# A change to a kernel

A Trainium2 kernel in raw Bass. Each change is traced through the code before it is run; then its result is given, and at the end why.

## The inputs

The reference program's inputs, by name, type and shape:

~~~text
x: float32 [6250, 128]
src: int32 [200000]
dst: int32 [200000]
edge_attr_64: float32 [200000, 64]
edge_type_8: int32 [200000]
edge_weight: float32 [200000]
L0_gnn_W: float32 [128, 128]
L0_gnn_b: float32 [128]
L1_gnn_node_proj_w: float32 [128, 128]
L1_gnn_node_proj_b: float32 [128]
L1_gnn_edge_W: float32 [2, 8, 128, 128]
L1_gnn_edge_b: float32 [2, 8, 128]
L1_gnn_gru_wih: float32 [2, 384, 128]
L1_gnn_gru_whh: float32 [2, 384, 128]
L1_gnn_gru_bih: float32 [2, 384]
L1_gnn_gru_bhh: float32 [2, 384]
L1_gnn_out_w: float32 [128, 128]
L1_gnn_out_b: float32 [128]
L2_gnn_W: float32 [8, 128, 16]
L2_gnn_a: float32 [8, 32, 1]
L2_gnn_ln_gamma: float32 [128]
L2_gnn_ln_beta: float32 [128]
L3_gnn_global_state: float32 [64]
L3_gnn_Wm1: float32 [128, 256]
L3_gnn_bm1: float32 [128]
L3_gnn_Wm2: float32 [128, 128]
L3_gnn_bm2: float32 [128]
L3_gnn_Wu1: float32 [128, 320]
L3_gnn_bu1: float32 [128]
L3_gnn_Wu2: float32 [128, 128]
L3_gnn_bu2: float32 [128]
L3_gnn_ln_g: float32 [128]
L3_gnn_ln_b: float32 [128]
~~~

## The kernel

This version passes the check below. Parts that the changes do not touch are left out, as marked.

~~~python
from contextlib import ExitStack
import concourse.bass as bass
from concourse import mybir
F32 = mybir.dt.float32
BF16 = mybir.dt.bfloat16
I32 = mybir.dt.int32
U8 = mybir.dt.uint8
U32 = mybir.dt.uint32
ALU = mybir.AluOpType
ACT = mybir.ActivationFunctionType
AX = mybir.AxisListType.X
ds = bass.ds
# ... lines 13 to 22 left out
GC = 14
GE = GC * P
NG = -(-E // GE)
# ... lines 26 to 30 left out
ED = 64
# ... lines 32 to 51 left out
NW = 39
# ... lines 53 to 66 left out
def build(nc, x, xT, src, dst, edge_type, edge_weight, edge_attr, wpack, mats, rowpack, colpack, out):
# ... lines 68 to 91 left out
    def sems(prefix, names):
        made = [nc.alloc_semaphore(name=f"{prefix}_{n}") for n in names.split()]
        in_stage.extend(made)
        return made
# ... lines 96 to 99 left out
    with ExitStack() as whole:
# ... lines 101 to 110 left out
        wt_late = sb(whole, "wt_late", [P, (NW - W_HEADS) * P])
# ... lines 112 to 128 left out
        S = sb(whole, "S", [P, NT, 2 * H])
# ... lines 130 to 144 left out
        def W(i, n=1):
            return wt_early[:, i * P:(i + n) * P] if i < W_HEADS else wt_late[:, (i - W_HEADS) * P:(i - W_HEADS + n) * P]
        with ExitStack() as ctx:
# ... lines 148 to 156 left out
            x_in, src_in, dst_in, typ_in, wgt_in, w_in, small_in, iotas, mini, minis, made, chain, rowed, stored = sems(
                "setup", "x_in src_in dst_in typ_in wgt_in w_in small_in iotas mini minis made chain rowed stored")
            with nc.Block() as block:
                @block.sync
                def _(sp):
# ... lines 162 to 171 left out
                    sp.dma_start(wt_late[:], wpack[:, W_HEADS * P:NW * P]).then_inc(w_in, 16)
# ... lines 173 to 256 left out
        with ExitStack() as ctx:
# ... lines 258 to 279 left out
            iotas, mins, turned, nwin, cums, sels, itp, table, stored, chain, lastm, lastt, tcol, trow = sems(
# ... lines 281 to 283 left out
            product, taken, split = sems("h", "product taken split")
# ... lines 285 to 403 left out
        with ExitStack() as ctx:
# ... lines 405 to 433 left out
            PS = ps(ctx, "prep_PS", [P, 8, 512])
            prefix, total = PS[:, 0, 0:BK], PS[:, 1, 0:BK]
            tps = PS[:, 2, 0:NT * 4].rearrange("p (t w) -> p t w", w=4)
            over_all = PS[0:1, 7, 0:1]
            placed = [PS[:, 3 + b, 0:5 * BK] for b in range(2)]
            dps = [PS[0:4, 5 + b, 0:P] for b in range(2)]
# ... lines 440 to 442 left out
            item_ready = sems("prep", " ".join(f"item_ready{s}" for s in range(SL)))
            zeroed, posted, hotd, hot_key, scaled, wdone, prefix_ready, prefix_free, hot_rank, place_ready, place_free = sems(
                "prep", "zeroed posted hotd hot_key scaled wdone prefix_ready prefix_free hot_rank place_ready place_free")
            product, done, chain, final, turned, dsq, rooted, tidy, hscaled, stored, listed, filled, copied, cleared, over_ready = sems(
                "prep", "product done chain final turned dsq rooted tidy hscaled stored listed filled copied cleared over_ready")
            totalled, slots_out, begun, taken = sems("prep", "totalled slots_out begun taken")
            fields_blank, recs_blank = sems("prep", "fields_blank recs_blank")
            KEY_STEPS, RANK_STEPS, ADD_STEPS = 5, 8, 2
            STEPS = KEY_STEPS + RANK_STEPS + ADD_STEPS
            with nc.Block() as block:
# ... lines 453 to 507 left out
                def _(act):
# ... lines 509 to 511 left out
                    with act.Fori(0, n) as i:
                        for s in range(SL):
# ... lines 514 to 517 left out
                            for c in range(GC):
                                for f in range(2):
                                    ins = act.activation(OJF[:, par, c, f, :], OJ[:, par, c, :], ACT.Copy,
                                                         scale=fld[:, par, f, c:c + 1])
                            ins.then_inc(scaled, 1)
                    for q in range(NTQ):
                        t0, t1 = q * TQ, min((q + 1) * TQ, NT)
                        act.wait_ge(filled, q + 1)
                        act.copy(TB[:, t0:t1].rearrange("j i f r -> j (i f r)"),
                                 PS[0:NT, 3 + q % 2 * 2:5 + q % 2 * 2].rearrange("p b n -> p (b n)")[:, 0:(t1 - t0) * 2 * P]
# ... lines 528 to 675 left out
                    V.memset(TB[:, NT:NTP], 0.0).then_inc(cleared, 1)
                    own.step(V.tensor_scalar(cntinv[:], deg[:, 1, :], 1.0, None, ALU.max))
                    own.step(V.reciprocal(cntinv[:], cntinv[:]))
                    own.step(V.tensor_scalar(has[:], deg[:, 1, :], 0.0, None, ALU.is_gt))
                    dve.wait_ge(totalled, 1)
                    own.step(V.tensor_scalar(flag[:], over_all, 0.0, None, ALU.is_gt))
                    own.step(V.tensor_scalar(tmore[:], turns_to[:, 0:NCH + 1], float(SL // FS), None, ALU.mult))
                    own.step(V.tensor_scalar(tmore[:], tmore[:], flag[:, 0:1], None, ALU.mult))
                    own.step(V.tensor_scalar(tmore[:, NCH:], tmore[:, NCH:], 1.0, None, ALU.max))
                    own.step(V.tensor_copy(turns_o[:], tmore[:]))
                @block.tensor
                def _(pe):
                    def ranks(i, s):
                        k, par = i * SL + s, s % 2
                        pe.wait_ge(item_ready[s], i * 16 + 16)
                        passed(pe, tick)
                        b0 = pe.value_load(itm[0:1, s, 3:4], min_val=0, max_val=(NT - 2) * NT)
                        pe.wait_ge(hot_key, k + 3)
                        pe.wait_ge(prefix_free, k + 1)
                        held = cnt[:, ds(b0, BK)]
                        pe.matmul(prefix, identb[:], held, start=True, stop=False)
                        for c in range(GC):
                            pe.matmul(prefix, trib[:], OJ[:, par, c, :], start=False, stop=c == GC - 1)
                        pe.matmul(total, identb[:], held, start=True, stop=False)
                        for c in range(GC):
                            mm = pe.matmul(total, onesb[:], OJ[:, par, c, :], start=False, stop=c == GC - 1)
                        mm.then_inc(prefix_ready, 1)
                    def place(k, s):
                        par = s % 2
                        pe.wait_ge(hot_rank, k + 2)
                        pe.wait_ge(scaled, k + 3)
                        pe.wait_ge(wdone, k + 3)
                        pe.wait_ge(place_free, k + 2)
                        for c in range(GC):
                            mm = pe.matmul(placed[par], OHr[:, par, c, :], OJF[:, par, c].rearrange("p f b -> p (f b)"),
                                           start=c == 0, stop=c == GC - 1)
                        mm.then_inc(place_ready, 1)
                    def degrees(k, s):
                        par = s % 2
                        pe.wait_ge(hotd, k + 3)
                        pe.wait_ge(done, k + 3)
                        for c in range(GC):
                            mm = pe.matmul(dps[par], wm[:, par, :, c], OHd[:, par, c, :], start=c == 0, stop=c == GC - 1)
                        mm.then_inc(product, 1)
                    pe.wait_ge(zeroed, 1)
                    pe.wait_ge(fields_blank, 1)
                    pe.matmul(prefix, zero[:], zero[:, 0:BK], start=True, stop=True)
                    pe.matmul(total, zero[:], zero[:, 0:BK], start=True, stop=True).then_inc(prefix_ready, 1)
                    pe.matmul(placed[0], zero[:], OJF[:, 0, 0].rearrange("p f b -> p (f b)"), start=True, stop=True
                              ).then_inc(place_ready, 1)
                    for b in range(2):
                        pe.matmul(dps[b], zero[:, 0:4], zero[:], start=True, stop=True).then_inc(product, 1)
                    n = pe.value_load(turns_to[0:1, NCH:NCH + 1], min_val=1, max_val=KCAP // SL)
                    with pe.Fori(0, n) as i:
                        for s in range(SL):
                            k = i * SL + s
                            ranks(i, s)
                            place(k - 1, (s - 1) % SL)
                            degrees(k, s)
                    place(n * SL - 1, SL - 1)
                    pe.wait_ge(final, 1)
                    for t in range(NT):
                        mm = pe.transpose(tps[:, t, :], acc[0:4, t * P:(t + 1) * P], ident[0:4, 0:4])
                    mm.then_inc(turned, 1)
                    for q in range(NTQ):
                        if q >= 2:
                            pe.wait_ge(copied, q - 1)
                        for i in range(q * TQ, min((q + 1) * TQ, NT)):
                            b, a = 3 + q % 2 * 2 + (i - q * TQ) // 2, (i - q * TQ) % 2 * 2 * P
                            for f in range(2):
                                mm = pe.matmul(PS[0:NT, b, a + f * P:a + f * P + P], RECS[:, f, i * NT:(i + 1) * NT], identb[:],
                                               start=True, stop=True)
                        mm.then_inc(filled, 1)
                    pe.wait_ge(over_ready, 1)
                    pe.matmul(over_all, nsum[:], ones[:, 0:1], start=True, stop=True).then_inc(totalled, 1)
        parts.close()
        def turns(eng, to, c, body):
            t0 = eng.value_load(to[0:1, ds(c, 1)], min_val=0, max_val=KCAP // SL)
            t1 = eng.value_load(to[0:1, ds(c + 1, 1)], min_val=0, max_val=KCAP // SL)
            with eng.If(t0 < t1):
# ... lines 756 to 761 stand in the diff
            with ExitStack() as ctx:
                ctx.callback(end_stage)
                G = sb(ctx, f"{name}_G", [P, sl, GC, D])
                OH = sb(ctx, f"{name}_OH", [P, 2, GC, P])
                idx = sb(ctx, f"{name}_idx", [P, NG * GC], I32)
                rid = sb(ctx, f"{name}_rid", [P, sl, GC], I32)
                nxt = sb(ctx, f"{name}_nxt", [1, sl, 4], I32)
                itm = sb(ctx, f"{name}_itm", [P, sl, 4], I32)
                hs = sl // 2
                PS = ps(ctx, f"{name}_PS", [P, 8, 512])
                wp = [PS[:, 6, 0:P], PS[:, 4, 0:P]]
                count = PS[:, 1:4:2, HW_:512] if weighted else PS[:, 5:8:2, HW_:512]
                OHf = OH[:].rearrange("p a c n -> p (a c n)")
                buf = [OHf[:, k * CW:(k + 1) * CW] for k in range(4)]
                st = sb(ctx, f"{name}_st", [P, 2 * TC])
                cuts = [0, GC] if rest else [0, 4, 8, 12, GC] if attr else list(range(GC + 1))
                steps = [range(a, b) for a, b in zip(cuts, cuts[1:])]
                gathered = [sems(name, " ".join(f"gathered{s}_{h}" for h in range(len(steps)))) for s in range(sl)]
                items_in = sems(name, "items_in0 items_in1")
                idx_in, nxt_in, picked, added, product, oh_ready, chain, rows_ready, acc_ready, done = sems(
                    name, "idx_in nxt_in picked added product oh_ready chain rows_ready acc_ready done")
                if rest:
                    dst2 = sb(ctx, f"{name}_dst2", [P, NG * GC], I32)
                    dsts_in, = sems(name, "dsts_in")
                if weighted:
                    wgt = sb(ctx, f"{name}_wgt", [P, NG * GC])
                if factored:
                    exs = sb(ctx, f"{name}_exs", [P, sl, GC * H])
                    ex_in = sems(name, " ".join(f"ex_in{s}" for s in range(sl)))
                dst_of = dst2 if rest else dstI
                if attr:
                    at_ = sb(ctx, f"{name}_at", [P, sl, GC // 2, P])
# ... lines 794 to 799 stand in the diff
                    def _(sp):
                        sp.dma_start(idx[:], index).then_inc(idx_in, 16)
                        if rest:
                            sp.dma_start(dst2[:], dst2p_d).then_inc(dsts_in, 16)
                        if weighted:
                            sp.dma_start(wgt[:], wgt_d).then_inc(dsts_in, 16)
                        n = sp.value_load(to[0:1, NCH:NCH + 1], min_val=1, max_val=KCAP // sl)
                        first_items = items_d[0:sl, :].rearrange("k f -> (k f)").unsqueeze(0)
                        sp.dma_start(nxt[:].rearrange("a k f -> a (k f)"), first_items).then_inc(nxt_in, 16)
                        with sp.Fori(0, n) as i:
                            sp.wait_ge(picked, i * sl + sl)
                            sp.dma_start(nxt[:].rearrange("a k f -> a (k f)"),
                                         items_d[ds(i * sl + sl, sl), :].rearrange("k f -> (k f)").unsqueeze(0)).then_inc(nxt_in, 16)
                            for s in range(sl):
                                k = i * sl + s
                                if s % hs == 0:
                                    sp.wait_ge(added, k + hs)
                                    sp.dma_start(itm[:, s:s + hs, :].rearrange("p k f -> p (k f)"),
                                                 items_d[ds(k, hs), :].rearrange("k f -> (k f)").unsqueeze(0).to_broadcast([P, hs * 4])
                                                 ).then_inc(items_in[s // hs], 16)
                                if factored:
                                    for a in range(2):
                                        sp.dma_start(exs[:, s, a * (GC * H // 2):(a + 1) * (GC * H // 2)],
                                                     exf_d[a][ds(k, 1)].rearrange("a p f -> (a p) f")).then_inc(ex_in[s], 16)
                                if attr:
                                    if s % hs == 0:
                                        sp.wait_ge(items_in[s // hs], i * 16 + 16)
                                        passed(sp, tick)
                                    g = sp.value_load(itm[0:1, s, 2:3], min_val=0, max_val=NG - 1)
                                    sp.dma_start(at_[:, s].rearrange("p q n -> p (q n)"),
                                                 edge_attr[ds(g, 1)].rearrange("a p n -> (a p) n")).then_inc(attr_in[s], 16)
                        run.sync(sp)
                    @block.scalar
                    def _(act):
                        def items(i):
                            for s in range(sl):
                                for h, cs in enumerate(steps):
# ... lines 837 to 842 stand in the diff
                            with act.Fori(1, NCH) as c:
                                run.scalar(act, c)
                            run.scalar_late(act, NCH - 1)
                        else:
# ... lines 847 to 852 stand in the diff
                        n = pool.value_load(to[0:1, NCH:NCH + 1], min_val=1, max_val=KCAP // sl)
                        with pool.Fori(0, n) as i:
                            for s in range(sl):
                                pool.wait_ge(picked, i * sl + s + 1)
                                pool.wait_ge(added, i * sl + s + 1)
                                passed(pool, tick)
                                for h, cs in enumerate(steps):
                                    for c in cs:
                                        pool.indirect_dma_start(
                                            G[:, s, c, :], None, table,
                                            bass.IndirectOffsetOnAxis(ap=rid[:, s, c:c + 1].bitcast(U32), axis=0)
                                        ).then_inc(gathered[s][h], 16)
                    @block.vector
                    def _(dve):
                        dve.sem_inc(added, sl)
                        V.tensor_copy(count, iota_row[:].rearrange("p (a n) -> p a n", a=2)).then_inc(chain, 1)
                        first = 1
                        if not rest:
                            V.memset(acc[:], 0.0).then_inc(chain, 1)
                            first = 2
                        dve.wait_ge(chain, first)
                        if rest:
                            dve.wait_ge(dsts_in, 32 if weighted else 16)
                        def pick(s):
                            g_ = dve.value_load(nxt[0:1, s, 2:3], min_val=0, max_val=NG - 1)
                            V.tensor_copy(rid[:, s], idx[:, ds(g_ * GC, GC)]).then_inc(picked, 1)
                        dve.wait_ge(idx_in, 16)
                        dve.wait_ge(nxt_in, 16)
                        for s in range(sl):
                            pick(s)
                        def items(i):
                            own = Chain(dve, chain)
                            own.base = i * sl + first
                            g = [None] * sl
                            def one_hot(s):
                                dve.wait_ge(items_in[s // hs], i * 16 + 16)
                                passed(dve, tick)
                                g[s] = dve.value_load(itm[0:1, s, 2:3], min_val=0, max_val=NG - 1)
                                for a in range(2):
                                    oh = V.scalar_tensor_tensor(
                                        out=OH[:, s % 2, :, a * HP:(a + 1) * HP], in0=over(dst_of[:, ds(g[s] * GC, GC)], HP),
                                        scalar=itm[:, s, 0:1], in1=rows(count[:, a, :], GC), op0=ALU.subtract, op1=ALU.is_equal)
                                if weighted:
                                    own.step(oh)
                                    oh = V.tensor_tensor(out=OH[:, s % 2], in0=OH[:, s % 2],
                                                         in1=over(wgt[:, ds(g[s] * GC, GC)], P), op=ALU.mult)
                                oh.then_inc(oh_ready, 1)
                            def own_part(s, h=0):
                                if factored:
                                    dve.wait_ge(gathered[s][0], i * 16 * GC + 16 * GC)
                                    dve.wait_ge(ex_in[s], i * 32 + 32)
                                    V.tensor_tensor(out=G[:, s].rearrange("p c (h j) -> p (c h) j", h=H),
                                                    in0=G[:, s].rearrange("p c (h j) -> p (c h) j", h=H),
                                                    in1=over(exs[:, s], HD),
                                                    op=ALU.mult).then_inc(rows_ready, 1)
                                if attr:
                                    cs = steps[h]
                                    dve.wait_ge(gathered[s][h], i * 16 * len(cs) + 16 * len(cs))
                                    dve.wait_ge(ep_ready, (i * sl + s) * len(steps) + h + 1)
                                    ga = G[:, s, cs.start:cs.stop].rearrange("p (q a) f -> p q (a f)", a=2)
                                    V.tensor_tensor(out=ga, in0=ga, in1=ep[:, cs.start // 2:cs.stop // 2], op=ALU.add
                                                    ).then_inc(summed, 1)
                            dve.wait_ge(nxt_in, i * 16 + 32)
                            one_hot(0)
                            for h in range(len(steps) if attr else 1):
                                own_part(0, h)
                            for s in range(sl):
                                k = i * sl + s
                                if s + 1 < sl:
                                    one_hot(s + 1)
                                    own_part(s + 1)
                                col = dve.value_load(itm[0:1, s, 1:2], min_val=0, max_val=N - 1)
                                dve.wait_ge(product, k + 1)
                                dve.wait_ge(added, k + sl)
                                V.tensor_tensor(out=acc[:, ds(col, P)], in0=acc[:, ds(col, P)], in1=wp[s % 2],
                                                op=ALU.add).then_inc(added, 1)
                                passed(dve, tick)
                                pick(s)
                                if attr and s + 1 < sl:
                                    for h in range(1, len(steps)):
                                        own_part(s + 1, h)
                        def chunk(c, end):
                            turns(dve, to, c, items)
                            t1 = dve.value_load(to[0:1, ds(c + 1, 1)], min_val=0, max_val=KCAP // sl)
                            dve.wait_ge(added, t1 * sl + sl)
                            dve.sem_inc(acc_ready, 1)
                            end(dve, c)
                            dve.wait_ge(done, c + 1)
                        if rest:
                            chunk(0, run.vector_front)
                            with dve.Fori(1, NCH) as c:
                                chunk(c, run.vector)
                            run.vector_late(dve, NCH - 1)
                        else:
                            with dve.Fori(0, NCH) as c:
                                chunk(c, run.vector)
                    @block.tensor
                    def _(pe):
                        def items(i):
                            def attr_product(j):
                                s, h = j // len(steps), j % len(steps)
                                if h == 0:
                                    pe.wait_ge(attr_in[s], i * 16 + 16)
                                for q in range(steps[h].start // 2, steps[h].stop // 2):
                                    mm = pe.matmul(ep[:, q, :], at_[:, s, q, :], W(W_M1E, 2), start=True, stop=True)
                                mm.then_inc(ep_ready, 1)
                            if attr:
                                for j in range(AHEAD):
                                    attr_product(j)
                            for s in range(sl):
                                k = i * sl + s
                                for h, cs in enumerate(steps):
                                    j = s * len(steps) + h
                                    if attr and j + AHEAD < sl * len(steps):
                                        if j:
                                            pe.wait_ge(summed, i * sl * len(steps) + j)
                                        attr_product(j + AHEAD)
                                    if attr:
                                        pe.wait_ge(rows_ready, i * sl * len(steps) + j + 1)
                                    else:
                                        pe.wait_ge(gathered[s][h], i * 16 * len(cs) + 16 * len(cs))
                                    if h == 0:
                                        pe.wait_ge(oh_ready, k + 1)
# ... lines 976 to 984 stand in the diff
                            end(pe, c)
                            pe.wait_ge(done, c + 1)
                        if rest:
                            for c in range(NCH):
                                chunk(c, run.tensor if c else run.tensor_front)
                            run.tensor_late(pe, NCH - 1)
                        else:
                            with pe.Fori(0, NCH) as c:
                                chunk(c, run.tensor)
        def block_pass(name, recd=None):
            gcn = name == "gcn"
            with ExitStack() as ctx:
                ctx.callback(end_stage)
                H3 = sb(ctx, f"{name}_H3", [P, 3, NB], BF16)
                if gcn:
                    recw = sb(ctx, f"{name}_recw", [P, NTP * NT])
                    rowsb = HB[:].bitcast(BF16).rearrange("p (a n) -> p a n", a=2)
                    recd = RECS[:, 1, :]
                else:
                    rowsb = sb(ctx, f"{name}_rows", [P, 2, NB], BF16)
                    exr = sb(ctx, f"{name}_exr", [P, 2, NT, H])
                hsT = sb(ctx, f"{name}_hsT", [P, 2, HU[-1], P], BF16)
                hd = sb(ctx, f"{name}_hd", [P, 2, HU[-1], P])
                msg = sb(ctx, f"{name}_msg", [P, 2, HU[-1], P])
                GP = ps(ctx, f"{name}_GP", [P, 8, 512])
                gp = [GP[:, 3 * b:3 * b + 3].rearrange("p a n -> p (a n)").rearrange("p (b n) -> p b n", n=P) for b in range(2)]
                accp, odd = GP[:, 6, 0:P], GP[:, 7, 0:P]
                U = len(HU)
                W2 = 2 * U
                first_of = [sum(HU[:u]) for u in range(U)]
                rows_in = sems(name, "rows_in0 rows_in1")
                ex_in = sems(name, "ex_in0 ex_in1")
                chain, scaled, stored, part, rest, hotT, hotD, got, weighed, added, taken, back = sems(
                    name, "chain scaled stored part rest hotT hotD got weighed added taken back")
                listed, = sems(name, "listed")
                with nc.Block() as block:
                    @block.sync
                    def _(sp):
                        if gcn:
                            sp.wait_ge(rest, 2 * NCH)
                        else:
                            for c in range(NCH):
                                sp.wait_ge(scaled, c + 1)
                                sp.dma_start(heads_d[c * CW:(c + 1) * CW].rearrange("(t p) f -> p t f", p=P),
                                             tiles3(HB[:, c * CW:(c + 1) * CW])).then_inc(stored, 16)
                        def load(n, ip):
                            sp.wait_ge(hotT, n * W2 + (ip + 1) * U)
                            sp.dma_start(rowsb[:, ip], slot_d[ds(n * 2 + ip, 1), 0].rearrange("i j r -> i (j r)").to_broadcast([P, NB])
                                         ).then_inc(rows_in[ip], 16)
                            if not gcn:
                                sp.wait_ge(weighed, n * W2 + (ip + 1) * U)
                                sp.dma_start(exr[:, ip].rearrange("p b h -> p (b h)"), exb_d[ds(n * 2 + ip, 1)].rearrange("i p f -> (i p) f")
                                             ).then_inc(ex_in[ip], 16)
                        for ip in range(2):
                            load(0, ip)
                        if gcn:
                            sp.dma_start(dst2_d.rearrange("g (p c) -> p g c", c=GC),
                                         d2I.rearrange("p (g c) -> p g c", c=GC)).then_inc(listed, 16)
                        with sp.Fori(1, NT // 2) as n:
                            for ip in range(2):
                                load(n, ip)
                        load(NT // 2, 0)
                        if gcn:
                            sp.wait_ge(listed, 16)
                        for ip in range(2):
                            sp.wait_ge((rows_in if gcn else ex_in)[ip], 16 * (NT // 2 + 1 - ip))
                        if gcn:
                            sp.wait_ge(hotT, NT * U + W2)
                            sp.dma_start(tiles3(HB[:]), gcn_d.rearrange("(t p) f -> p t f", p=P)).then_inc(back, 16)
                            sp.wait_ge(hotD, NT * U)
                            sp.dma_start(X[:], x).then_inc(back, 16)
                            sp.wait_ge(back, 32)
                    @block.vector
                    def _(dve):
                        dve.sem_inc(hotT, W2)
                        dve.sem_inc(weighed, W2)
                        dve.sem_inc(got, 2)
                        dve.sem_inc(added, 2)
                        own = Chain(dve, chain)
                        own.step(V.memset(acc[:, NPAD:], 0.0))
# ... lines 1065 to 1072 left out
                        for a in range(2):
                            for c in range(NCH):
                                at = slice(c * CW, (c + 1) * CW)
                                dve.wait_ge(part, a * NCH + c + 1)
                                V.tensor_tensor(out=acc[:, at], in0=(acc if a else HB)[:, at], in1=H3[:, a, at],
                                                op=ALU.subtract).then_inc(rest, 1)
# ... lines 1079 to 1089 left out
                        def target_hot(n, v):
                            ip, u, par = v // U, v % U, v % 2
                            at, nb = first_of[u], HU[u]
                            dve.wait_ge(added, n * W2 + v + 1)
                            V.tensor_tensor(out=hd[:, par, 0:nb], in0=over(recd[:, ds(n * (2 * NT) + (ip * NT + at), nb)], P),
                                            in1=rows(iota1[:], nb), op=ALU.is_equal).then_inc(hotD, 1)
                        def weigh(n, v):
# ... lines 1097 to 1101 left out
                            dve.wait_ge(added, n * W2 + v + 1)
# ... lines 1103 to 1130 left out
                    def _(act):
                        act.sem_inc(taken, 1)
                        for a in range(3):
                            for c in range(NCH):
                                at = slice(c * CW, (c + 1) * CW)
                                if a:
                                    act.wait_ge(rest, (a - 1) * NCH + c + 1)
# ... lines 1138 to 1140 left out
                        with act.Fori(0, NT) as i:
                            act.wait_ge(added, i * U + U + 2)
                            act.copy(acc[:, ds(i * P, P)], accp).then_inc(taken, 1)
                    @block.tensor
                    def _(pe):
# ... lines 1146 to 1156 left out
                        def adds(n, v):
# ... lines 1158 to 1165 left out
                            mm.then_inc(added, 1)
# ... lines 1167 to 1183 left out
        def banks(PS, b, n=CW):
            return PS[:, b:b + 2].rearrange("p a n -> p (a n)")[:, 0:n]
        HW_ = CW // 2
        def transformer(ctx, name, l, PS, node_tile, bank=0):
            tb = sb(ctx, f"{name}_tb", [P, 2, T * D])
            pp = [PS[:, bank + 2 * s:bank + 2 * s + 2] for s in range(2)]
            tprod, = sems(name, "tprod")
            copied = sems(name, "tcopied0 tcopied1")
            stored = sems(name, "stored0 stored1")
# ... lines 1193 to 1234 left out
        def gcn_end(ctx, name, PS, buf, st, acc_ready, done):
            st_, r, sq, xT = buf
            ap_, tp, hp = banks(PS, 0), banks(PS, 2), PS[:, 2:4, 0:HW_]
            staged, turned, nchain, var_ready, rooted, normed, xturned, xcopied, hprod, hready = sems(
                name, "staged turned nchain var_ready rooted normed xturned xcopied hprod hready")
            table = transformer(ctx, name, 0, PS, lambda m, t: HB[:, m * CW + t * P:m * CW + (t + 1) * P], bank=4)
# ... lines 1241 to 1306 left out
        def gru_parts(name, l, PS, buf):
            rg, zg, ng, hs = (b.rearrange("p (a n) -> p a n", a=2) for b in buf)
            gp = [PS[:, 2 * k:2 * k + 2, 0:HW_] for k in range(4)]
            gprod, gates, pre, tanhed, gchain, hready = sems(name, "gprod gates pre tanhed gchain hready")
# ... lines 1311 to 1343 left out
        def ggnn_next(ctx, name, PS, buf, st, acc_ready, done):
            hs = buf[3]
            kept, = sems(name, "kept")
            gru, table = gru_parts(name, 0, PS, buf), transformer(ctx, name, 1, PS, lambda c, t: hs[:, t * P:(t + 1) * P])
# ... lines 1348 to 1365 left out
        def ggnn_end(ctx, name, PS, buf, st, acc_ready, done):
            r, sq, xT, hs = buf
            op_, tp, xp, sp_ = banks(PS, 0), banks(PS, 2), banks(PS, 4), PS[:, 6, 0:TC * 2 * H]
            gru = gru_parts(name, 1, PS, buf)
            oprod, nchain, var_ready, rooted, normed, xturned, xcopied, heads = sems(
# ... lines 1371 to 1405 left out
        def gat_end(ctx, name, PS, buf, st, acc_ready, done):
            st_, r, sq, xT = buf
            ap_, tp, hp = banks(PS, 0), banks(PS, 2), banks(PS, 4)
            staged, turned, nchain, var_ready, rooted, xturned, xcopied, mprod, kept, stored = sems(
# ... lines 1410 to 1475 left out
        def mpnn_end(ctx, name, PS, buf, st, acc_ready, done):
            as_, xs, xT, u = buf
            r, sq = xs, as_
            tp, xp, mp = banks(PS, 0), banks(PS, 2), banks(PS, 4)
            staged, turned, xcopied, uprod, nchain, hidden, delta, var_ready, rooted, stored = sems(
# ... lines 1481 to 1533 left out
        aggregate("gcn_edges", gcn_d, src_d, gcn_end, rest="weights", sl=FS)
# ... lines 1535 to 1545 left out
        with ExitStack() as ctx:
# ... lines 1547 to 1556 left out
            iotas, maxed, turned, diag, spread, tables, stored, chain, recs_in = sems(
# ... lines 1558 to 1612 left out
        def spare(k, w=H, n=1):
            at = 2 * GE + k * NT * H
            return acc[:, at:at + n * NT * w].rearrange("p (t h) -> p t h", h=w)
        low, b_lo, b_hi, b_now = (spare(k) for k in range(4))
        sm = spare(4, 2 * H)
        lows = acc[:, ACCW - 1:ACCW]
        assert 2 * GE + 6 * NT * H < ACCW
        def block_attention(name):
            with ExitStack() as ctx:
# ... lines 1622 to 1640 left out
                ex_stored = sems(name, "ex_stored0 ex_stored1")
                rows_in = sems(name, "rows_in0 rows_in1")
                hotT, hotS, x_ready, x_free, diff, exped, part1, rest1, part2, split, dens, chain, setup, summed = sems(
# ... lines 1644 to 1823 left out
        def attention(name):
            sl = FS
            with ExitStack() as ctx:
# ... lines 1827 to 1843 left out
                gathered = sems(name, " ".join(f"gathered{s}" for s in range(sl)))
                idx_ready = sems(name, " ".join(f"idx_ready{s}" for s in range(sl)))
                ex_stored = sems(name, " ".join(f"ex_stored{s}" for s in range(sl)))
                masked, item_ready, done, window_in, oht_ready, sj_ready, chain, diff, exped, exh_ready, exh_free, zeroed, summed, \
                        tested, counted = sems(
# ... lines 1849 to 1988 left out
        with nc.If(n_rounds > 0):
            nc.all_engine_barrier()
            with ExitStack() as ctx:
                ctx.callback(end_stage)
                ends, = sems("ends", "ends")
# ... lines 1994 to 2000 left out
            with nc.Fori(0, ROUNDS):
                with ExitStack() as ctx:
                    ctx.callback(end_stage)
                    chain, drawn, stored = sems("draw", "chain drawn stored")
# ... lines 2005 to 2035 left out
        aggregate("gat_edges", heads_d, src_d, gat_end, rest="factors", sl=FS)
        gat.close()
        aggregate("mpnn_edges", msg_d, src_d, mpnn_end, attr=True, sl=SL)
# ... lines 2039 to 2043 left out
def lay_out(np, x, src, dst, edge_attr_64, edge_type_8, edge_weight, L0_gnn_W, L0_gnn_b, L1_gnn_node_proj_w,
# ... lines 2045 to 2051 left out
    attr = np.zeros((NG * GE, ED), f32)
    attr[0:E] = edge_attr_64
# ... lines 2054 to 2082 left out
    return {
# ... lines 2084 to 2087 left out
        'edge_attr': attr.reshape(NG, P, GC // 2, 2, ED).transpose(0, 3, 4, 2, 1).reshape(NG, P, GC // 2 * P),
# ... lines 2089 to 2109 left out
~~~

## The check

Each version is built for the chip and then run in the instruction-level simulator with its race detector on. The run must end, and the outputs must be finite and agree with the reference within bounds. A version can fail by a data race, a semaphore race, a deadlock, NaN or inf, wrong values, a read of memory that it has not written, or a refusal by the build. The simulator fills memory that was never written with NaN and refuses most reads of bytes that still belong to an earlier tile.

## Change 1, to the kernel above

~~~diff
--- before.py
+++ after.py
@@ -756,6 +756,7 @@
                 with eng.Fori(t0, t1) as i:
                     body(i)
         AHEAD = 3
+        BEAT = 768
         def aggregate(name, table, index, stage, rest=None, attr=False, sl=SL):
             to = turns_o if rest else turns_to[:, (sl // SL - 1) * (NCH + 1):(sl // SL) * (NCH + 1)]
             weighted, factored = rest == "weights", rest == "factors"
@@ -794,6 +795,10 @@
                     ep = PS[:, 0:4].rearrange("p b (h n) -> p (b h) n", h=2)[:, 0:GC // 2]
                     attr_in = sems(name, " ".join(f"attr_in{s}" for s in range(sl)))
                     ep_ready, summed = sems(name, "ep_ready summed")
+                beaten = not rest and not attr
+                if beaten:
+                    beat, multiplied = sems(name, "beat multiplied")
+                    spare = [PS[:, b:b + 2, 0:BEAT // 2] for b in (0, 2)]
                 run = stage(ctx, name, PS, buf, st, acc_ready, done)
                 with nc.Block() as block:
                     @block.sync
@@ -837,6 +842,16 @@
                                     act.wait_ge(summed, (i * sl + s) * len(steps) + h + 1)
                                     part = G[:, s, cs.start:cs.stop]
                                     act.activation(part, part, ACT.Relu).then_inc(rows_ready, 1)
+                        def beats(i):
+                            for j in range(sl * GC):
+                                k, c = i * sl + j // GC, j % GC
+                                if c == 0:
+                                    act.wait_ge(oh_ready, k + 1)
+                                if c == 1:
+                                    act.wait_ge(added, k + sl)
+                                else:
+                                    act.wait_ge(multiplied, k * (GC - 1) + max(c - 1, 0) + 1)
+                                act.activation(spare[j % 2], wt_late[:, 0:BEAT].rearrange("p (a n) -> p a n", a=2), ACT.Copy).then_inc(beat, 1)
                         run.before(act)
                         if rest:
                             run.scalar_front(act, 0)
@@ -847,6 +862,8 @@
                             with act.Fori(0, NCH) as c:
                                 if attr:
                                     turns(act, to, c, items)
+                                if beaten:
+                                    turns(act, to, c, beats)
                                 run.scalar(act, c)
                     @block.gpsimd
                     def _(pool):
@@ -976,9 +993,15 @@
                                         if factored:
                                             pe.wait_ge(rows_ready, k + 1)
                                         pe.wait_ge(added, k + sl - 1)
+                                    if beaten:
+                                        pe.wait_ge(beat, i * sl * GC + j + 1)
                                     for c in cs:
                                         mm = pe.matmul(wp[s % 2], G[:, s, c, :], OH[:, s % 2, c, :], start=c == 0, stop=c == GC - 1)
+                                    if beaten and h < GC - 1:
+                                        mm.then_inc(multiplied, 1)
                                 mm.then_inc(product, 1)
+                        if beaten:
+                            pe.sem_inc(multiplied, 1)
                         def chunk(c, end):
                             turns(pe, to, c, items)
                             pe.wait_ge(acc_ready, c + 1)
~~~

### Trace

1. The hunks, in order.
- Hunk 1 adds the constant `BEAT = 768`.
- Hunk 2 adds `beaten = not rest and not attr`, semaphores `beat` and `multiplied`, and `spare`: two views of `PS`, banks 0-1 and 2-3, columns 0:384, shape [P, 2, 384].
- Hunk 3 adds `beats(i)` on ScalarE. It waits on `oh_ready`, `added` and `multiplied`, copies `wt_late[:, 0:768]` into `spare[j % 2]`, and increments `beat`.
- Hunk 4 calls `turns(act, to, c, beats)` before `run.scalar(act, c)` in the branch without `rest`.
- Hunk 5 makes PE wait on `beat` before each step's matmul, increment `multiplied` for h < 13, and increment it once up front.

2. Which calls are beaten? The printed calls pass `rest="weights"`, `rest="factors"` or `attr=True`, so `beaten` is false in all three. A call with neither can stand only in lines 1535 to 1545, which are left out. The stages `ggnn_next` and `ggnn_end` have no printed caller. The trace takes the beaten path as live, with `cuts = list(range(15))`: 14 steps of one column, h = c, and `j = s*14 + h` on both engines.

3. Are the operands legal? The output is a ScalarE write of a 4-byte element to PSUM, which the Trainium skill's "PSUM — Partial Sum Buffer" allows. It spans two banks, as does the input of the existing `act.copy(TB..., PS[0:NT, 3+..:5+..])`; the one-bank limit is stated for matmuls. The input [P, 2, 384] matches the output shape. The 768 columns need NW - W_HEADS >= 6; the value of W_HEADS is left out. The new `spare` is local to `aggregate` and does not rebind the later `def spare`.

4. Who wrote the input? `sp.dma_start(wt_late[:], ...).then_inc(w_in, 16)` fills the whole tensor in the setup stage, several stages earlier. No printed line writes it afterwards, so the new reads meet no writer.

5. Do the banks collide within the item loop? `wp` is banks 6 and 4. With `weighted` false, `count = PS[:, 5:8:2, ...]` is banks 5 and 7. `ep` (banks 0-3) exists only under `attr`. The beats touch banks 0-3 only, and the printed item loop has no other user of them.

6. The counts of `multiplied`. It starts at 1 and gains 13 per item. After matmul c (c < 13) of item k it holds 1 + 13k + c + 1. The ScalarE waits are:
- c = 0: 13k + 1, met once matmul 12 of item k-1 is done. For k = 0 this is 1, the `sem_inc`.
- c = 2: 13k + 2, met by matmul 0 of item k.
- c = 13: 13k + 13, met by matmul 11 of item k.
So beat c follows matmul c-2, and matmul c waits `beat >= 14k + c + 1`, which is beat c. For k = 5, c = 7: ScalarE waits for 72, produced by matmul 5 (1 + 65 + 6 = 72), and PE waits for `beat` 78. The numbers agree.

7. The c = 1 wait, `added >= k + sl`. `added` starts at sl and the add of item m raises it to sl + m + 1, so the wait means the add of item k-1 is done. That add waits `product >= k`, which is matmul 13 of item k-1. That matmul needs no beat after beat 13 of k-1, which ScalarE issues earlier. For k = 0 the wait is met by `dve.sem_inc(added, sl)`.

8. Is there a cycle through `oh_ready`? Beat 0 of item k waits `oh_ready >= k + 1`. For s > 0, VectorE issues `one_hot(s+1)` before it waits `product` for s, so the one-hot of k depends only on product k-2. For s = 0 it follows the add of k-1. It also needs `items_in`, where sync waits `added >= k + hs`, the add of an item at least sl - hs + 1 places back. None of these depends on a beat of item k, so the loop advances. On the last item, ScalarE's final wait 13k + 13 is reached and PE's final wait 14k + 14 equals the total of beats.

9. The initial `pe.sem_inc(multiplied, 1)` stands before the chunk loop and waits for nothing. A chunk with t0 = t1 skips items on both engines through the same `turns`. Indices i are global across chunks, so the counts carry over.

10. Can a wait be met by different increments? `beat` is incremented only by ScalarE activations and `multiplied` only by PE. Matmuls complete in program order, as the Trainium skill's "TensorE: Matmul & The Clock Gate" states. The one mixed case is value 1: the sequencer increment against matmul 0's increment. Matmul 0 waits for beat 0, which waits for value 1, so the sequencer increment comes first. In item k+1, matmul 0 waits for beat 0 of k+1, which ScalarE issues after passing all its waits of item k. The matmul at h = 13 carries only `product`, so no instruction gets two increments.

11. Do two beats race on the same `spare` buffer? Beat j and beat j-2 write the same bytes, so a completion chain is required.
- c >= 2: the wait covers matmul c-2, which waited on beat j-2's completion increment.
- c = 0: the wait covers matmul 12 of k-1, which waited on beat 12, that is j-2.
- c = 1: `added` covers the add of k-1, hence matmul 13, hence beat 13, again j-2.
GC = 14 is even, so `j % 2` keeps its parity across items and trips. Beats j and j-1 use different banks.

12. Do the beats race with the end stage, which uses `banks(PS, 0)`, `banks(PS, 2)` and `gp`? Going forward, PE runs `end(pe, c)` after matmuls that waited for the chunk's last beat. VectorE waits `added >= t1*sl + sl` first, and that chains back to the last beat. ScalarE's own end work is left out.

13. Going backward, PE and VectorE pass `wait_ge(done, c + 1)` before the next chunk; ScalarE has no such printed wait. Its first beat waits `oh_ready >= k + 1`, which VectorE raises only after its `dve.wait_ge(done, c + 1)`. All later beats follow that wait on the same queue. What `done` covers is left out; banks 4-7 of `gp` are handed back to `wp` and `count` through the same wait.

14. Do the beats destroy live data? They overwrite columns 0:384 of banks 0-3 with finite weights, and no printed line reads `spare`. ScalarE writes leave the written-bits alone. Whether an end stage carries anything in banks 0-3 from one chunk to the next lies in lines left out.

15. Weighing. The counts of `beat` and `multiplied` close for the first, middle and last items, no cycle appears, and each rewrite of `spare` is chained to the write two beats back. The riskiest new access is the first beat of a chunk into banks 0-1 after the previous end stage. It is closed by `act.wait_ge(oh_ready, k + 1)` behind `dve.wait_ge(done, c + 1)`. The remaining doubt is the unseen end-stage code. The beats only pace PE and leave the values unchanged, so the forecast is a pass.

Verdict before the run: it passes the check (chance of passing: 77 in 100).

### Result

The version passed the check. It also gave the right result on a Trainium2 chip.

## Why change 1 passed

A near version failed with a data race:

~~~text
RaceCondition: Single-core race (core 0)
WRITE(ggnn0_edges_PS) without proper synchronization with prior op WRITE(ggnn0_edges_PS) which is Activation instruction #3354, but this WRITE is only synchronized with Activation instructions through #3353.
Prior Instruction I-5732 : ACT Activation wait:S[ggnn0_edges_multiplied]>=R[Activation_tmp_5729] out=[dt.float32@ggnn0_edges_PS_set:[[4096, 128], [512, 2], [1, 384]]] in=[dt.float32@wt_late_set:[[1152, 128], [1, 768]], 0, 1, 0] func=ActivationFunctionType.Copy  update:S[ggnn0_edges_beat]++1
[cut]
~~~

From that version to this one:

~~~diff
--- before.py
+++ after.py
@@ -799,5 +799,5 @@
                 if beaten:
                     beat, multiplied = sems(name, "beat multiplied")
-                    spare = PS[:, 0:2, 0:BEAT // 2]
+                    spare = [PS[:, b:b + 2, 0:BEAT // 2] for b in (0, 2)]
                 run = stage(ctx, name, PS, buf, st, acc_ready, done)
                 with nc.Block() as block:
@@ -845,6 +845,12 @@
                         def beats(i):
                             for j in range(sl * GC):
-                                act.wait_ge(multiplied, i * sl * GC + j + 1)
-                                act.activation(spare, wt_late[:, 0:BEAT].rearrange("p (a n) -> p a n", a=2), ACT.Copy).then_inc(beat, 1)
+                                k, c = i * sl + j // GC, j % GC
+                                if c == 0:
+                                    act.wait_ge(oh_ready, k + 1)
+                                if c == 1:
+                                    act.wait_ge(added, k + sl)
+                                else:
+                                    act.wait_ge(multiplied, k * (GC - 1) + max(c - 1, 0) + 1)
+                                act.activation(spare[j % 2], wt_late[:, 0:BEAT].rearrange("p (a n) -> p a n", a=2), ACT.Copy).then_inc(beat, 1)
                         run.before(act)
                         if rest:
@@ -995,8 +1001,6 @@
                                         mm.then_inc(multiplied, 1)
                                 mm.then_inc(product, 1)
-                                if beaten:
-                                    pe.sem_inc(multiplied, 1)
                         if beaten:
-                            pe.sem_inc(multiplied, 2)
+                            pe.sem_inc(multiplied, 1)
                         def chunk(c, end):
                             turns(pe, to, c, items)
~~~

The exposed place is the rewrite of `spare` by successive ScalarE copies. By the message's rule, a ScalarE write must be chained to the completion of the earlier ScalarE write of the same bytes, even though both are on one engine. The Trainium skill's "ScalarE: Activation LUTs" states that back-to-back ACTIVATEs overlap.

In the near version every beat wrote one `spare`. `multiplied` started at 2 and gained one per step, so `act.wait_ge(multiplied, i * sl * GC + j + 1)` was met by the step two back. That step had waited only for the beat two back, so the beat just before stayed unordered. The message shows that gap of one: the write is synchronized through #3353, while the prior write, I-5732, is #3354. The later write is cut; it is likely the next beat. Both copies carry the same values, and harm on a chip is not run.

This version keeps the distance of two but writes `spare[j % 2]`, banks 0-1 and 2-3 in turn, so the previous writer of a buffer is beat j-2. The waits cover that beat:
- c >= 2: `multiplied >= 13k + c` is matmul c-2.
- c = 0: 13k + 1 is matmul 12 of item k-1.
- c = 1: `added >= k + sl` follows matmul 13 of item k-1.

Each of these matmuls waited on `beat`.

The trace in hindsight. Step 11 decided it: each write to `spare[j % 2]` was chained to beat j-2, which is the last writer of that buffer. The near version also reached beat j-2, but there the last writer was beat j-1, which no wait covered. No step that the verdict rests on is false. Step 2's claim that a beaten call can stand only in lines 1535 to 1545 is more than the print supports, since later lines such as 2005 to 2035 and 2039 to 2043 are left out as well. Step 15 ranked the first beat of a chunk as riskiest, while the near run points at step 11.

Step 2 guessed that a beaten call exists; the message names `ggnn0_edges_PS` and `ggnn0_edges_beat`, which confirms it. Step 3 left the width of `wt_late` open; the message shows rows of 1152, enough for 768. Steps 12 to 14 rested on left-out end-stage lines; the pass shows no race with them, and the chip result shows no live data lost in banks 0-3.

To carry over. When one engine rewrites a scratch PSUM buffer in a loop paced by another engine's semaphore, count which earlier write the wait actually covers and compare it with the last writer of that buffer. If nothing else orders the writes (no wait on the previous write, no explicit drain), a wait that reaches two steps back needs two alternating buffers.
